# A change to a kernel

A Trainium2 kernel in raw Bass. Each change is traced through the code before it is run; then its result is given, and at the end why.

## The inputs

From the reference program:

~~~python
kernel_name = 'mk_recurrent_d2_jaxref_r8_d0f701'
~~~

The reference program's inputs, by name, type and shape:

~~~text
L0_attn_q: float32 [2, 1024, 256]
L0_attn_Wq: float32 [256, 2048]
L0_attn_bq: float32 [2048]
L0_attn_Wk: float32 [256, 128]
L0_attn_bk: float32 [128]
L0_attn_Wv: float32 [256, 128]
L0_attn_bv: float32 [128]
L0_attn_Wo: float32 [2048, 256]
L0_attn_bo: float32 [256]
L0_ffn_router_weight: float32 [64, 256]
L0_ffn_e_bias: float32 [64]
L0_ffn_w_gate: float32 [64, 256, 88]
L0_ffn_w_up: float32 [64, 256, 88]
L0_ffn_w_down: float32 [64, 88, 256]
L0_ffn_sh_gate: float32 [256, 88]
L0_ffn_sh_up: float32 [256, 88]
L0_ffn_sh_down: float32 [88, 256]
L1_attn_weight_qkv: float32 [384, 256]
L1_attn_weight_proj: float32 [256, 256]
L1_ffn_w_fc: float32 [1024, 256]
L1_ffn_w_proj: float32 [256, 1024]
~~~

## The kernel

This version passes the check below. Parts that the changes do not touch are left out, as marked.

~~~python
from contextlib import ExitStack
import concourse.bass as bass
from concourse import mybir
F32 = mybir.dt.float32
F16 = mybir.dt.float16
I32 = mybir.dt.int32
I16 = mybir.dt.int16
ACT = mybir.ActivationFunctionType
ALU = mybir.AluOpType
AX = mybir.AxisListType
P = 128
BATCH, SEQ, D = 2, 1024, 256
NTOK = BATCH * SEQ
NT = NTOK // P
KH = D // P
HQ, DH = 16, 128
NE, FF, TOPK, GROUPS, TOPG = 64, 88, 8, 8, 4
PER_G = NE // GROUPS
# ... lines 19 to 21 left out
REP1 = NH1 // NKV1
GS1 = (REP1 + 2) * HD1
QKV1 = NKV1 * GS1
FF1 = 4 * D
# ... lines 26 to 29 left out
NG = NE // GE
# ... lines 31 to 33 left out
A_BITS, A_BASE = 0x0FF0, 0x0F00
XR = 8
WG = 2
# ... lines 37 to 64 stand in the diff
KV1 = NKV1 * HD1
LAST = NP - 1
AHEAD = 3
WSCALE = 256.0
QKV_PARTS = ((slice(0, REP1 * HD1), WSCALE * 0.5 / HD1 ** 0.5), (slice(REP1 * HD1, GS1), WSCALE))
def build(nc, q, router, Wkv, Wo, shared, sd, wgu_d, wdn_d, wqkv, wpo, wpo4, wfc, wpj, out):
    x_v = q.rearrange("p (t d) -> p t d", d=D)
    out_v = out.rearrange("b (t p) d -> p (b t) d", p=P)
    tok_d = nc.dram_tensor("tok_d", (NTOK + P, D + NE), F32, kind="Internal").ap()
# ... lines 74 to 76 left out
    with ExitStack() as ctx:
# ... lines 78 to 82 left out
        def bk_(i):
            return two[i // 2][:, (i % 2) * 512:(i % 2) * 512 + 512]
        x = sb("x", [P, NT, D])
        xr = sb("xr", [P, NT, D + NE])
        xn, s_sig = xr[:, :, 0:D], xr[:, :, D:D + NE]
# ... lines 88 to 90 left out
        wfcT = sb("wfcT", [P, KH, FF1], F16)
        wpjT = sb("wpjT", [P, FF1 // P, D], F16)
        wqT_hi = sb("wqT_hi", [P, KH, QKV1], F16)
        wqT_lo = sb("wqT_lo", [P, KH, QKV1], F16)
        wpoT = sb("wpoT", [P, KH, D])
        wpoS = [sb(f"wpoS{i}", [P, D]) for i in range(2)]
        WoS = sb("WoS", [P, D])
        router_s = sb("router_s", [P, KH * NE + NE])
        rwT = router_s[:, 0:KH * NE].rearrange("p (k e) -> p k e", k=KH)
        eb_b = router_s[:, KH * NE:KH * NE + NE]
        shared_s = sb("shared_s", [P, 2 * KH * FF + D])
        sgu = shared_s[:, 0:2 * KH * FF].rearrange("p (m k f) -> p m k f", m=2, k=KH)
        bo_b = shared_s[:, 2 * KH * FF:2 * KH * FF + D]
# ... lines 104 to 115 left out
        gwv = sb("gwv", [P, 2])
        thr = sb("thr", [P, 2])
        nthr = sb("nthr", [P, 2])
# ... lines 119 to 125 left out
        idxE = sb("idxE", [P, NE], I32)
        nmax = sb("nmax", [P, NT])
        rsum = sb("rsum", [P, NT])
        rinv = sb("rinv", [P, NT])
# ... lines 130 to 138 stand in the diff
        F = sb("F", [P, 14848])
        zero = F[:, 0:ZW0]
        def f_te(at):
            return F[:, at:at + 1024].rearrange("p (t e) -> p t e", t=NT)
# ... lines 143 to 158 left out
        Wk_s, Wv_s = [Wkv_s[:, 256 * i:256 * i + 256].rearrange("p (k n) -> p k n", k=KH) for i in range(2)]
# ... lines 160 to 163 left out
        sdn = F[0:FF, 14402:14658]
# ... lines 165 to 169 left out
        wfc_s, wpj_s = F[:, 0:2048], F[:, 2048:4096]
        wqkv_s = F[:, 4096:4864].rearrange("p (k n) -> p k n", k=KH)
        wpo4_s = F[:, 10752:11776]
        tern_tmp = F[:, 8704:10752]
        acc1 = F[:, 10752:14848].rearrange("p (t d) -> p t d", t=NT)
        oT = [F[:, 8128 + UW * i:8128 + UW * i + UW] for i in range(2)]
        at = [0]
        def l1(n):
            at[0] += n
            assert at[0] <= 10752, at
            return F[:, at[0] - n:at[0]]
        xh = [l1(GT * D).rearrange("p (q d) -> p q d", q=GT) for _ in range(2)]
        xT_hi, xT_lo = [l1(GT * D // 2).bitcast(F16).rearrange("p (k n) -> p k n", k=KH) for _ in range(2)]
# ... lines 183 to 185 left out
        pr = l1(D).rearrange("p (g r d) -> p g r d", r=REP1, d=HD1)
# ... lines 187 to 194 left out
        wgu = [w[:, 0:704].rearrange("p (e k n) -> p e k n", e=WG, k=KH) for w in ring]
        wdn = [w[0:FF, 704:1216].rearrange("p (e n) -> p e n", e=WG) for w in ring]
        xg = [W[:, 3648 + 320 * r:3968 + 320 * r] for r in range(7)] + [F[:, 7808:8128]]
        xgT = [W[:, 5888 + 256 * r:6144 + 256 * r].rearrange("p (k n) -> p k n", k=KH) for r in range(2)]
        hT = [W[0:FF, 6400 + 128 * r:6528 + 128 * r] for r in range(2)]
        eth = [W[:, 6656 + 128 * r:6656 + 128 * r + FF] for r in range(2)]
# ... lines 201 to 222 left out
        ld_w1 = sem("ld_w1")
        ld_wo = sem("ld_wo")
        ld_w2 = sem("ld_w2")
        ld_sh = sem("ld_sh")
        ld_e = [sem(f"ld_e{r}") for r in range(WR)]
        consts, ident_ready, zero_ready = sem("consts"), sem("ident_ready"), sem("zero_ready")
        pool_seq = sem("pool_seq")
        wos_done = sem("wos_done")
# ... lines 231 to 238 left out
        kv_ps, kv_ready, vt_ps, v_hi_ready, v_ready, gsum_ready, gw_ps, gw_ready, tern_ready, wq_hi_ready, wq_lo_ready = [sem(n) for n in (
# ... lines 240 to 243 left out
        sgu_ps, stanh_ready, shT_ready, sdn_ps, sy_ready, acc_init = [sem(n) for n in (
# ... lines 245 to 266 left out
        def heads(a):
            return a.unsqueeze(2).to_broadcast([P, NKV1, REP1, HD1])
# ... lines 269 to 276 left out
        def q_cols(w, cols):
            return w[:, :, :].rearrange("p k (g c) -> p (k g) c", c=GS1)[:, :, cols]
        def root_cols(p):
            return slice(0 if p + 2 < NP else 2 * GT, 3 * GT if p >= 0 else 2 * GT)
        block = ctx.enter_context(nc.Block())
        @block.sync
        def _(sp):
            for c in range(4):
                sp.dma_start(x[:, 4 * c:4 * c + 4, :], x_v[:, 4 * c:4 * c + 4, :]).then_inc(ld_x[c], 16)
                if c == 0:
                    sp.dma_start(router_s[:, :], router).then_inc(ld_w0, 16)
            sp.dma_start(Wkv_s, Wkv).then_inc(ld_kv, 16)
            sp.dma_start(A[:, 4096:8192], Wo).then_inc(ld_wo, 16)
            def clear(i):
                sp.dma_start(acc_d[i].rearrange("(p t) d -> p (t d)", p=P).rearrange("p (r z) -> p r z", z=ZW0),
                             zero.unsqueeze(1).to_broadcast([P, (NTOK + P) * D // P // ZW0, ZW0])).then_inc(acc_init, 16)
            def load_experts(g):
                r = g % WR
                sp.dma_start(ring[r][:, 0:704], wgu_d[g]).then_inc(ld_e[r], 16)
                sp.dma_start(ring[r][0:FF, 704:1216], wdn_d[g]).then_inc(ld_e[r], 16)
            sp.wait_ge(zero_ready, 1)
            clear(0)
            for h in range(2):
                sp.wait_ge(xn_ready, HT * h + HT)
                sp.wait_ge(sig_ready, h + 1)
                sp.dma_start(tok_v[:, HT * h:HT * h + HT, :], xr[:, HT * h:HT * h + HT, :]).then_inc(xn_stored, 16)
                if h == 0:
                    sp.dma_start(tok_d[NTOK:NTOK + P, :], xr[:, 0, :]).then_inc(xn_stored, 16)
                    sp.dma_start(shared_s[:, :], shared).then_inc(ld_sh, 16)
                    sp.dma_start(sdn, sd).then_inc(ld_sh, 16)
# ... lines 307 to 309 left out
            for g in range(2, WR):
                load_experts(g)
# ... lines 312 to 328 stand in the diff
            sp.wait_ge(y_ps, NE)
            sp.wait_ge(y_added[0], 16 * (NE // 2))
            load_acc(0, 0)
            load_acc(0, 1)
            sp.wait_ge(y_added[1], 16 * (NE // 2))
# ... lines 334 to 338 left out
            for p in range(NP):
                if p < LAST:
                    sp.wait_ge(out_ready, p + 1)
                for q_ in range(GT):
                    t = p + NP * q_
                    if p == LAST:
                        sp.wait_ge(out_last, q_ + 1)
                    sp.dma_start(out_v[:, t, :], x[:, t, :]).then_inc(out_stored, 16)
            sp.wait_ge(out_stored, 16 * NT)
        @block.gpsimd
        def _(pool):
            step = [0]
            def then(ins):
                step[0] += 1
                ins.then_inc(pool_seq, 1)
                pool.wait_ge(pool_seq, step[0])
# ... lines 355 to 366 left out
            then(pool.affine_select(out=before16[:, :], in_=before16[:, :], compare_op=ALU.is_gt, fill=-1.0,
# ... lines 368 to 372 left out
            def root(c):
                cols = slice(4 * c, 4 * c + 4)
                pool.wait_ge(ln1_var, c + 1)
                pool.tensor_tensor(rstd[:, cols], lnv[:, cols], expo[:, 0:4], ALU.pow).then_inc(ln1_pow, 1)
# ... lines 377 to 422 left out
            def add_shared(p):
                pool.tensor_tensor(pair(tot, p), pair(tot, p), pair(xn, p), ALU.add).then_inc(acc_ready, 1)
# ... lines 425 to 428 left out
            def add_gated(p):
# ... lines 430 to 433 left out
                pool.tensor_tensor(pair(x, p), pair(x, p), tg[p % 2], ALU.add).then_inc(x1_ready, 1)
            def weigh(p):
# ... lines 436 to 438 left out
                pool.tensor_tensor(tdv.rearrange("p (g r d) -> p g r d", r=REP1, d=HD1), heads(dkv[:, :, HD1:2 * HD1]),
                                   td[:, :].rearrange("p (g r) -> p g r", r=REP1).unsqueeze(3)
                                   .to_broadcast([P, NKV1, REP1, HD1]), ALU.mult).then_inc(tdv_ready, 1)
            def finish(p):
                pool.wait_ge(s1_used, GT * p + GT)
                pool.tensor_tensor(pair(x, p), pair(x, p), zu, ALU.add).then_inc(out_ready, 1)
# ... lines 445 to 470 left out
        def _(sc):
            step = [0]
            def then(ins):
                step[0] += 1
                ins.then_inc(act, 1)
                sc.wait_ge(act, step[0])
# ... lines 477 to 479 left out
            sc.activation(warm[:, :], warm[:, :], ACT.Tanh)
            def norm(t):
                sc.wait_ge(rstd_ready, t // 4 + 1)
                sc.activation(xn[:, t, :], x[:, t, :], ACT.Identity, bias=nmr[:, t:t + 1], scale=rstd[:, t:t + 1])\
                    .then_inc(xn_ready, 1)
            def take_xT(t):
                sc.wait_ge(xT_ps, t + 1)
                sc.activation(xT[:, t, :, :], bk_(t % 2)[:, 0:D].rearrange("p (k n) -> p k n", k=KH), ACT.Copy)\
                    .then_inc(xT_ready, 1)
            def take_tanh(h):
                sc.wait_ge(logits_ps, h + 1)
                sc.activation(s_sig[:, HT * h:HT * h + HT, :], bk_(2 + h).rearrange("p (t e) -> p t e", t=HT), ACT.Tanh,
                              scale=0.5).then_inc(tanh_ready, 1)
            def sigmoid(h):
                sc.wait_ge(sc_ready, h + 1)
                sc.activation(s_sig[:, HT * h:HT * h + HT, :], s_sig[:, HT * h:HT * h + HT, :], ACT.Copy, bias=0.5, scale=0.5)\
# ... lines 496 to 507 left out
            def take_k(c):
                sc.wait_ge(kv_ps, 2 * c + 1)
                sc.activation(kT[:, 512 * c:512 * c + 512], bk_(4 + 2 * (c % 2)), ACT.Identity, bias=bks[:, 0:1],
                              scale=1.0 / DH).then_inc(kv_ready, 1)
            def take_vT(c):
                sc.wait_ge(kv_ps, 2 * c + 2)
                sc.activation(vT[:, 512 * c:512 * c + 512], bk_(5 + 2 * (c % 2)), ACT.Identity, bias=bvc, scale=1.0)\
                    .then_inc(kv_ready, 1)
            def take_v(c):
                sc.wait_ge(vt_ps, c + 1)
                sc.activation(v_hi[:, 4 * c:4 * c + 4, :], bk_(c % 2).rearrange("p (t d) -> p t d", t=4), ACT.Copy)\
                    .then_inc(v_hi_ready, 1)
            def number(g, t0, t1):
                sc.wait_ge(hot_a_ready, g + 1)
                for t in range(t0, t1):
                    sc.activation(hot_a[:, t], hot_a[:, t], ACT.Copy, scale=tid[:, t:t + 1]).then_inc(tid_ready, 1)
# ... lines 524 to 534 left out
            number(0, 0, ACT_T // 2)
            take_vT(3)
            number(0, ACT_T // 2, ACT_T)
# ... lines 538 to 554 stand in the diff
                sc.activation(v_i[:, 1], pos(1).rearrange("p (e t) -> p t e", t=NT), ACT.Copy).then_inc(pos_act, 1)
                sc.activation(v_i[:, 2:4], bk_(0).rearrange("p (g e t) -> p g t e", g=2, t=NT), ACT.Copy).then_inc(pos_act, 1)
            def exps(t):
                sc.wait_ge(nmax_ready, t + 1)
                if t >= 2:
                    sc.wait_ge(pT_ps, 2 * (t - 1))
                sc.activation(probs[t % 2], two[2][:, :], ACT.Exp, bias=nmax[:, t:t + 1], scale=1.0,
                              accum_out=rsum[:, t:t + 1]).then_inc(probs_ready, 1)
            def high_probs(t, h):
                sc.wait_ge(pT_ps, 2 * t + h + 1)
                if t >= 2:
                    sc.wait_ge(o_ps, t // 2)
                sc.activation(pT_hi[:, 4 * h:4 * h + 4, P * (t % 2):P * (t % 2) + P], bk_(0).rearrange("p (i j) -> p i j", i=4), ACT.Copy)\
                    .then_inc(pT_hi_ready, 1)
            def take_oT(u):
                sc.wait_ge(o_ps, u + 1)
                if u >= 2:
                    sc.wait_ge(wo_ps, 2 * u - 2)
# ... lines 573 to 585 stand in the diff
                    sc.wait_ge(gu_ps, n - 1)
                sc.activation(xgT[n % 2], bk_(2)[:, 0:D].rearrange("p (k n) -> p k n", k=KH), ACT.Copy)\
                    .then_inc(xgT_ready, 1)
            def take_h(n):
# ... lines 590 to 592 left out
                sc.activation(hT[n % 2], hT_bank[n % 2], ACT.Copy).then_inc(hT_ready, 1)
            turn(0)
            for n in range(NE):
                if n + 1 < NE:
                    turn(n + 1)
                sc.wait_ge(gu_ps, n + 1)
                if n >= 2:
                    sc.wait_ge(h_ready, n - 1)
                sc.activation(eth[n % 2], gu[n % 2][:, 0:FF], ACT.Tanh, scale=0.5).then_inc(gtanh_ready, 1)
                if n:
# ... lines 603 to 613 stand in the diff
                if n in NUMBER_AT:
# ... lines 615 to 621 stand in the diff
                                      accum_out=gsum[:, m:m + 1]).then_inc(gsum_ready, 1)
                        sc.wait_ge(gsum_ready, m + 1)
                if n == SUM_AT:
# ... lines 625 to 631 stand in the diff
            take_h(NE - 1)
            take_oT(NT // 2 - 1)
            sc.activation(warm[:, :], warm[:, :], ACT.Gelu)
            def gate(p):
# ... lines 636 to 641 left out
                elif p > 2:
                    sc.wait_ge(x1_ready, p - 2)
                for q_ in range(GT):
                    t = p + NP * q_
                    sc.activation(tg[p % 2][:, q_, :], tot[:, t, :], ACT.Tanh, scale=half_rden[:, t:t + 1]).then_inc(gate_ready, 1)
            def high_x(p):
# ... lines 648 to 651 left out
                sc.activation(xT_hi, bk_(0).rearrange("p (k n) -> p k n", k=KH), ACT.Copy).then_inc(xT_hi_ready, 1)
            def take_kv(p):
# ... lines 654 to 658 left out
                sc.activation(kv0[p % 2], old, ACT.Copy, scale=kvscale[p % 2][:, 0:1])
                sc.activation(own[p % 2][:, 0], old[:, :, HD1:2 * HD1], ACT.Copy, scale=kvscale[p % 2][:, 0:1])\
                    .then_inc(kv_ready1, 1)
            def gelu(p, j):
                n = FC * p + j
                sc.wait_ge(fc_ps, n + 1)
                sc.activation(fc_bank(n), fc_bank(n), ACT.Gelu, scale=gwv[:, 0:1]).then_inc(gelu_ready, 1)
                sc.wait_ge(gelu_ready, n + 1)
            def high(p, j):
                if p >= 2:
                    sc.wait_ge(z_ps, p - 1)
                sc.activation(hiT[p % 2][:, 512 * j:512 * j + 512], fc_bank(FC * p + j), ACT.Copy).then_inc(hi_ready, 1)
# ... lines 671 to 680 left out
            def half_tanh(p):
# ... lines 682 to 684 left out
                sc.activation(td[:, :], dif[:, :], ACT.Tanh, scale=kvscale[p % 2][:, 1:2]).then_inc(td_ready, 1)
            def take_attT(p):
                sc.wait_ge(attT_ps, p + 1)
                sc.activation(attT, bk_(6)[:, 0:3 * P].rearrange("p (k n) -> p k n", k=3), ACT.Copy).then_inc(attT_ready, 1)
            def gate2(p):
# ... lines 690 to 692 left out
                for q_ in range(GT):
                    sc.activation(tz[:, q_, :], z_bank(q_)[:, 0:D], ACT.Tanh, scale=zhalf[p % 2][:, q_:q_ + 1])\
# ... lines 695 to 715 left out
        def _(ve):
            step = [0]
            def mark(ins):
                step[0] += 1
                ins.then_inc(dve, 1)
                return step[0]
            def then(ins):
                ve.wait_ge(dve, mark(ins))
            def inverse(c):
                cols = slice(4 * c, 4 * c + 4)
                y = rstd[:, cols]
# ... lines 727 to 729 left out
                else:
                    ve.wait_ge(ln1_pow, c)
                    then(ve.tensor_tensor(lnt[:, cols], y, y, ALU.mult))
                    then(ve.scalar_tensor_tensor(out=lnt[:, cols], in0=lnt[:, cols], scalar=-0.5, in1=lnv[:, cols], op0=ALU.mult,
                                                 op1=ALU.mult))
                    then(ve.scalar_tensor_tensor(out=y, in0=lnt[:, cols], scalar=1.5, in1=y, op0=ALU.add, op1=ALU.mult))
                ve.scalar_tensor_tensor(out=nmr[:, cols], in0=mv[:, cols, 0], scalar=-1.0, in1=y, op0=ALU.mult, op1=ALU.mult)\
                    .then_inc(rstd_ready, 1)
            for c in range(4):
# ... lines 739 to 747 left out
                ve.tensor_scalar(lnv[:, 4 * c:4 * c + 4], mv[:, 4 * c:4 * c + 4, 1], EPS_LN, None, ALU.add).then_inc(ln1_var, 1)
            ve.wait_ge(ld_w0, 16)
            ve.tensor_scalar(eb_b, eb_b, 2.0, 1.0, ALU.mult, ALU.add).then_inc(bks_ready, 1)
            ve.wait_ge(ld_kv, 16)
            ve.tensor_scalar(bks[:, :], bkc, 1.0 / DH, None, ALU.mult).then_inc(bks_ready, 1)
# ... lines 753 to 764 stand in the diff
                ts = slice(HT * h, HT * h + HT)
                ve.wait_ge(tanh_ready, h + 1)
                ve.wait_ge(bks_ready, 2)
                ve.tensor_tensor(s_sc[:, ts, :], s_sig[:, ts, :], eb_b.unsqueeze(1).to_broadcast([P, HT, NE]), ALU.add)\
# ... lines 769 to 784 left out
                then(ve.tensor_tensor(gsp[:, ts, 0:GROUPS], t_hi3.rearrange("p (t g) j -> p t (g j)", t=HT),
                                      t_lo3.rearrange("p (t g) j -> p t (g j)", t=HT), ALU.add))
# ... lines 787 to 798 left out
                then(ve.tensor_scalar(flat(s_masked[:, ts, :]), flat(s_masked[:, ts, :]), 0.0, None, ALU.add))
# ... lines 800 to 805 left out
            def select(g0, g1):
                es = slice(GE * g0, GE * g1)
                then(ve.tensor_scalar(sel16[:, es, :], s_rep[:, :, es].rearrange("p t e -> p e t"), BIG / 2, None, ALU.is_ge))
                ve.tensor_tensor_scan(cum16[:, es, :].rearrange("p e t -> p (e t)"), keep16[:, es, :].rearrange("p e t -> p (e t)"),
                                      sel16[:, es, :].rearrange("p e t -> p (e t)"), 0.0, ALU.mult, ALU.add).then_inc(sel_ready, 1)
# ... lines 811 to 813 left out
            def low_v(c):
                ve.wait_ge(v_hi_ready, c + 1)
                ve.tensor_tensor(v_lo[:, 4 * c:4 * c + 4, :], bk_(c % 2).rearrange("p (t d) -> p t d", t=4),
                                 v_hi[:, 4 * c:4 * c + 4, :], ALU.subtract).then_inc(v_ready, 1)
            def head_sum(i):
                if i == 0:
                    ve.wait_ge(ld_wo, 16)
                cols = slice(D // 4 * i, D // 4 * i + D // 4)
                ve.tensor_reduce(WoS[:, cols], Wo_s.rearrange("p h n -> p n h")[:, cols, :], AX.X, ALU.add).then_inc(wos_done, 1)
# ... lines 823 to 825 left out
            def take_projected(t):
                ve.wait_ge(wo_ps, t - t % 2 + 2)
                u = ORDER[t]
                then(ve.scalar_tensor_tensor(out=s0[:, u, :], in0=bk_(1)[:, D * (1 - t % 2):D * (1 - t % 2) + D], scalar=rinv[:, t:t + 1], in1=bo_b,
                                             op0=ALU.mult, op1=ALU.add))
                ve.tensor_scalar(s0[:, u, :], s0[:, u, :], rden[:, u:u + 1], None, ALU.mult).then_inc(s0_ready, 1)
            def low_probs(t, h):
                ve.wait_ge(pT_hi_ready, 2 * t + h + 1)
                cols = slice(P * (t % 2), P * (t % 2) + P)
                ve.tensor_tensor(pT_lo[:, 4 * h:4 * h + 4, cols], bk_(0).rearrange("p (i j) -> p i j", i=4),
                                 pT_hi[:, 4 * h:4 * h + 4, cols], ALU.subtract).then_inc(pT_lo_ready, 1)
# ... lines 837 to 855 stand in the diff
                mark(ve.tensor_scalar(flat_g(a_i), flat_g(v_i[:, g]), A_BITS, None, ALU.bitwise_and))
                then(ve.tensor_scalar(flat_g(b_i), flat_g(v_i[:, g]), SB - 1, None, ALU.bitwise_and))
# ... lines 858 to 879 left out
            def spread_slots(g):
# ... lines 881 to 883 left out
                then(ve.tensor_reduce(slotR[:, :], slot_m, AX.X, ALU.add))
# ... lines 885 to 887 left out
            def take_indices(g):
                ve.wait_ge(idx_ps, g + 1)
                got = slot_out(g)[:, 0:GE]
                then(ve.tensor_scalar(empty[:, :], got, 0.5, trash[:, 0:1], ALU.is_lt, ALU.mult))
                ve.scalar_tensor_tensor(out=idxE[:, GE * g:GE * g + GE], in0=got, scalar=-1.0, in1=empty[:, :],
                                        op0=ALU.add, op1=ALU.add).then_inc(idxE_ready, 1)
# ... lines 894 to 896 left out
            hot_high(0)
            hot_low(0, SB)
# ... lines 899 to 918 stand in the diff
                then(ve.reciprocal(rden[:, :], den[:, :]))
                ve.tensor_scalar(half_rden[:, :], rden[:, :], 0.5, None, ALU.mult).then_inc(den_ready, 1)
# ... lines 921 to 931 left out
            def thresholds():
                ve.wait_ge(gw_ready, 1)
                mark(ve.tensor_scalar(gwc[:, :], gwv[:, 1:2], 0.5 / FF1, None, ALU.mult))
# ... lines 935 to 955 stand in the diff
                ve.wait_ge(gtanh_ready, n + 1)
                if n >= 2:
                    ve.wait_ge(hT_ps, n - 1)
                then(ve.scalar_tensor_tensor(out=h[n % 2], in0=eth[n % 2], scalar=1.0, in1=gu[n % 2][:, 0:FF],
                                             op0=ALU.add, op1=ALU.mult))
                ve.tensor_tensor(h[n % 2], h[n % 2], gu[n % 2][:, FF:2 * FF], ALU.mult).then_inc(h_ready, 1)
                if n >= 2:
                    put(n - 2)
                if n in PRODUCT_AT:
                    shared_product(PRODUCT_AT[n])
                if n in HOT_AT:
                    later_table(*HOT_AT[n])
                if n in SPREAD_AT:
# ... lines 969 to 976 stand in the diff
                    top(0)
                for step_ in beside(n):
                    attention_step(*step_)
# ... lines 980 to 988 stand in the diff
                ve.wait_ge(cs_ps, 1)
                ve.memset(wpj2[:, :, D:D + 1], 1.0)
                ve.scalar_tensor_tensor(out=wpj2[:, :, 0:D], in0=wpjT[:, :, :], scalar=float(FF1),
                                        in1=bk_(2)[:, 0:D].unsqueeze(1).to_broadcast([P, FF1 // P, D]), op0=ALU.mult,
                                        op1=ALU.subtract).then_inc(wpj2_ready, 1)
            def newton(p):
# ... lines 995 to 999 left out
                then(ve.scalar_tensor_tensor(out=y, in0=t_, scalar=1.5, in1=y, op0=ALU.add, op1=ALU.mult))
            def first_total(p):
                ve.wait_ge(acc_ld[p], 32)
                then(ve.tensor_tensor(pair(tot, p), pair(tot, p), pair(acc1, p), ALU.add))
                ve.tensor_tensor(pair(tot, p), pair(tot, p), pair(xn, p), ALU.add).then_inc(tot_first, 1)
# ... lines 1005 to 1007 left out
            def first_sum():
                ve.wait_ge(silu_first, 1)
                ve.tensor_tensor(pair(x, 0), pair(x, 0), tg[0], ALU.add).then_inc(x1_first, 1)
            def silu(p):
# ... lines 1012 to 1014 left out
                ve.scalar_tensor_tensor(out=tg[p % 2], in0=tg[p % 2], scalar=1.0, in1=pair(s0, p), op0=ALU.add, op1=ALU.mult)\
                    .then_inc(silu_ready if p >= 2 else silu_first, 1)
            def moments(p):
# ... lines 1018 to 1028 left out
                mark(ve.tensor_scalar(nv[:, 0:GT], var, EPS_LN, None, ALU.add))
                ve.wait_ge(dve, step[0])
                ins = ve.tensor_scalar(nv[:, GT:2 * GT], var, 1.0 + EPS_Q, EPS_Q * EPS_LN, ALU.mult, ALU.add)
# ... lines 1032 to 1036 left out
            def normalise(p):
                if p >= 2:
                    ve.wait_ge(xT1_ps, p - 1)
                for q_ in range(GT):
                    ve.tensor_scalar(xh[p % 2][:, q_, :], x[:, p + NP * q_, :], mv1[:, q_, 0:1], ny[:, GT + q_:GT + q_ + 1],
                                     ALU.subtract, ALU.mult).then_inc(xh_ready, 1)
# ... lines 1043 to 1051 left out
            def products(p):
                new = bk_(1)[:, 0:QKV1].rearrange("p (g c) -> p g c", g=NKV1)
                scale = kvscale[p % 2][:, 1:2]
# ... lines 1055 to 1059 left out
                ve.scalar_tensor_tensor(out=own[p % 2][:, 1], in0=new[:, :, GS1 - HD1:GS1], scalar=scale,
                                        in1=own[p % 2][:, 0], op0=ALU.mult, op1=ALU.add).then_inc(own_ready, 1)
# ... lines 1062 to 1064 left out
            def score_difference(p):
                ve.wait_ge(prod_ready, p + 1)
                ve.tensor_reduce(dif[:, :].rearrange("p (g r) -> p g r", r=REP1), pr, AX.X, ALU.add).then_inc(dif_ready, 1)
            def low(p, j):
# ... lines 1069 to 1073 left out
                cols = slice(512 * j, 512 * j + 512)
                ve.tensor_tensor(loT[p % 2][:, cols], fc_bank(n), hiT[p % 2][:, cols], ALU.subtract).then_inc(lo_ready, 1)
            def sum_squares(p):
# ... lines 1077 to 1079 left out
                ve.tensor_reduce(sq1, sq.rearrange("p (j t b) -> p t j b", j=FC, b=2), AX.XY, ALU.add).then_inc(sqsum_ready, 1)
            def spreads(p):
# ... lines 1082 to 1086 left out
                ve.scalar_tensor_tensor(out=nv[:, 2 * GT:3 * GT], in0=st3[:, 1, :], scalar=EPS_Q, in1=msq[:, :],
                                        op0=ALU.add, op1=ALU.subtract).then_inc(v_in, 1)
# ... lines 1089 to 1093 left out
            def silu2(p):
                if p:
                    ve.wait_ge(out_ready, p)
                for q_ in range(GT):
                    ve.wait_ge(ztanh_ready, GT * p + q_ + 1)
                    ve.scalar_tensor_tensor(out=zu[:, q_, :], in0=tz[:, q_, :], scalar=1.0, in1=z_bank(q_)[:, 0:D],
                                            op0=ALU.add, op1=ALU.mult).then_inc(zu_ready, 1)
# ... lines 1101 to 1157 left out
        def _(pe):
            pe.wait_ge(ident_ready, 1)
            def logits(t):
                pe.wait_ge(xT_ready, t + 1)
                for k in range(KH):
                    ins = pe.matmul(bk_(2 + t // 8)[:, NE * (t % 8):NE * (t % 8) + NE], xT[:, t, k, :], rwT[:, k, :],
                                    start=(k == 0), stop=(k == KH - 1))
                if t % 8 == 7:
                    ins.then_inc(logits_ps, 1)
            for t in range(NT):
# ... lines 1168 to 1170 left out
                for k in range(KH):
# ... lines 1172 to 1179 left out
            def turn_v(c):
# ... lines 1181 to 1183 left out
                for t in range(4):
                    at = P * (4 * c + t)
                    ins = pe.transpose(bk_(c % 2)[:, P * t:P * t + P], vT[:, at:at + P], ident[:, :])
                ins.then_inc(vt_ps, 1)
            def keys(c):
                if c >= 2:
                    pe.wait_ge(kv_ready, 2 * (c - 1) - 1)
                for k in range(KH):
                    ins = pe.matmul(bk_(4 + 2 * (c % 2)), Wk_s[:, k, :], xT[:, 4 * c:4 * c + 4, k, :], start=(k == 0),
                                    stop=(k == KH - 1))
                ins.then_inc(kv_ps, 1)
            def values(c):
                if c >= 2:
                    pe.wait_ge(kv_ready, 2 * (c - 1))
                for k in range(KH):
# ... lines 1199 to 1211 stand in the diff
                if 2 * c + j:
# ... lines 1213 to 1219 stand in the diff
                es = slice(GE * g0, GE * g1)
                out_ = bk_(0) if g1 - g0 == 2 else pos(g0)
                pe.matmul(out_, before16[:, :], sel16[:, es, :].rearrange("p e t -> p (e t)"), start=True, stop=False)
# ... lines 1223 to 1249 left out
            pe.wait_ge(kv_ready, 8)
            slots(0)
            indices(0)
# ... lines 1253 to 1259 stand in the diff
                positions(1, 2)
                positions(2, 4).then_inc(pos_ps, 1)
            def score(t):
                if t:
                    pe.wait_ge(probs_ready, t)
                else:
                    pe.wait_ge(shT_ready, NT // SC)
                for h in range(2):
                    at = (ORDER[t] // NP) * SEQ + 512 * h
                    rows = slice(P * ORDER[t], P * ORDER[t] + P)
                    ins = pe.matmul(two[2][:, 512 * h:512 * h + 512], vT[:, rows], kT[:, at:at + 512],
# ... lines 1271 to 1279 left out
                    ins = pe.transpose(bk_(0)[:, P * i:P * i + P], probs[t % 2][:, 512 * h + P * i:512 * h + P * i + P],
                                       ident[:, :])
                ins.then_inc(pT_ps, 1)
# ... lines 1283 to 1289 stand in the diff
                pe.wait_ge(pT_lo_ready, 4 * u + 4)
                if u:
                    pe.wait_ge(s0_ready, 2 * u)
# ... lines 1293 to 1299 left out
                ins.then_inc(o_ps, 1)
            def attention_step(t, step):
# ... lines 1302 to 1314 stand in the diff
                pe.wait_ge(xg_ld[n % XR], 16 * (n // XR + 1))
                if n:
                    pe.wait_ge(xgT_ready, n)
                for k in range(KH):
# ... lines 1319 to 1321 left out
            def up(n):
                pe.wait_ge(xgT_ready, n + 1)
                r = (n // WG) % WR
                pe.wait_ge(ld_e[r], 32 * (n // WG // WR + 1))
                if n >= 2:
                    pe.wait_ge(hT_ready, n - 1)
                for k in range(KH):
                    ins = pe.matmul(gu[n % 2], xgT[n % 2][:, k, :],
                                    wgu[r][:, n % WG, k, :], start=(k == 0), stop=(k == KH - 1))
# ... lines 1331 to 1334 left out
            def down(n):
# ... lines 1336 to 1338 left out
                pe.matmul(bk_(3)[:, 0:D], hT[n % 2], wdn[(n // WG) % WR][:, n % WG, :], start=True, stop=True)\
# ... lines 1340 to 1342 left out
            for n in range(NE):
                if n + 1 < NE:
# ... lines 1345 to 1348 left out
                if n == SUM_AT:
                    pe.wait_ge(gsum_ready, 2)
                    pe.wait_ge(y_ready, n - 2)
                    pe.matmul(bk_(3)[:, 0:2], ones[:, :], gsum[:, :], start=True, stop=True).then_inc(gw_ps, 1)
                    pe.wait_ge(gw_ready, 1)
                if n >= 2:
                    down(n - 2)
                if n == POS_AT:
                    later_positions()
                    pe.wait_ge(pos_act, 2)
# ... lines 1359 to 1365 stand in the diff
                    indices(TURN_AT[n])
                if n == START - 1:
                    score(0)
                for step_ in beside(n):
                    attention_step(*step_)
# ... lines 1371 to 1377 stand in the diff
            ins.then_inc(cs_ps, 1)
            project0(NT - 2)
            project0(NT - 1)
            def turn_x(p):
# ... lines 1382 to 1384 left out
                for q_ in range(GT):
                    for k in range(KH):
                        at = PW * k + P * q_
                        ins = pe.transpose(bk_(0)[:, at:at + P], xh[p % 2][:, q_, P * k:P * k + P], ident[:, :])
                ins.then_inc(xT1_ps, 1)
            def qkv(p):
# ... lines 1391 to 1393 left out
                for q_, cols, width in ((1, slice(0, QKV1), GS1), (0, slice(QKV1, 512), 2 * HD1)):
                    i = 0
                    for k in range(KH):
                        for part, w in ((xT_hi, wqT_hi), (xT_lo, wqT_hi), (xT_hi, wqT_lo)):
                            rhs = w[:, k, :].rearrange("p (g c) -> p g c", c=GS1)[:, :, GS1 - width:GS1]
                            ins = pe.matmul(bk_(1)[:, cols], part[:, k, P * q_:P * q_ + P], rhs, start=(i == 0), stop=(i == 5))
                            i += 1
                ins.then_inc(qkv_ps, 1)
            def fc(p, j):
# ... lines 1403 to 1406 left out
                for c in (2 * j, 2 * j + 1):
                    to = fc_bank(n)[:, PW * (c % 2):PW * (c % 2) + PW]
                    for i, (k, part) in enumerate((k, part) for k in range(KH) for part in (xT_hi, xT_lo)):
                        ins = pe.matmul(to, wfcT[:, k, P * c:P * c + P], part[:, k, :], start=(i == 0), stop=(i == 3))
                ins.then_inc(fc_ps, 1)
            def turn_att(p):
# ... lines 1413 to 1417 left out
                for k in range(KH):
                    ins = pe.transpose(bk_(6)[:, P + P * k:2 * P + P * k], tdv[:, P * k:P * k + P], ident[:, :])
                ins.then_inc(attT_ps, 1)
            def project(p):
# ... lines 1422 to 1426 left out
                for k in range(KH):
                    ins = pe.matmul(bk_(6)[:, D:2 * D], attT[:, 1 + k, :], wpoT[:, k, :], start=False, stop=(k == KH - 1))
                ins.then_inc(s1_ps, 1)
            def down1(p, j):
# ... lines 1431 to 1434 left out
                for q_ in range(GT):
                    for c in (2 * j, 2 * j + 1):
                        at = PW * c + P * q_
# ... lines 1438 to 1471 left out
def lay_out(inputs):
# ... lines 1473 to 1477 left out
    return {
# ... lines 1479 to 1486 left out
        "wpo4": _np.tile(a["L1_attn_weight_proj"].T.reshape(NKV1, REP1, HD1, D).transpose(0, 2, 1, 3).reshape(KV1, REP1 * D),
# ... lines 1488 to 1505 left out
~~~

## The check

Each version is built for the chip and then run in the instruction-level simulator with its race detector on. The run must end, and the outputs must be finite and agree with the reference within bounds. A version can fail by a data race, a semaphore race, a deadlock, NaN or inf, wrong values, a read of memory that it has not written, or a refusal by the build. The simulator fills memory that was never written with NaN and refuses most reads of bytes that still belong to an earlier tile. The race detector takes semaphore waits and drains, with what follows from them, as order. Queue order serves between TensorE's matmuls and transposes, except in the row-tile case below; on another engine it does not order a compute instruction's write after an earlier compute instruction's read, whatever the distance. It also counts as data races, when nothing orders them, two engines on one PSUM bank and 32-partition quadrant, reads included; two matmuls from different row tiles of one tiling mode into one bank and quadrant; and two Pool instructions in which different Q7 cores both read or both write the same 16 partitions, the cores being counted from each operand's start partition. A wait on an engine's compute instruction covers its earlier compute instructions. Most reads of SBUF or PSUM bytes last written under another tensor's name are refused, padding included.

## Change 1, to the kernel above

~~~diff
--- before.py
+++ after.py
@@ -37,28 +37,32 @@
 WR = 5
 YS = 4
 STEPS = 4
-START = 17
+START, END = 15, 62
 BESIDE = NT * STEPS
 ACT_T = 8
-SUM_AT, TERN_AT = 34, (38, 44, 50, 56)
+SUM_AT, TERN_AT = 34, (37, 39, 42, 44, 47, 49, 52, 54)
 ZW0 = 544
 SC = 4
-DOWN_AT = {1: (0, 0), 2: (0, 1), 5: (1, 0), 6: (1, 1), 9: (2, 0), 10: (2, 1), 13: (3, 0), 14: (3, 1)}
-UP_AT = {3: 1, 7: 2, 11: 3}
-PRODUCT_AT = {4: 1, 8: 2, 12: 3}
-POS_AT = 1
-HOT_AT = {2: (1, 0), 3: (1, 1), 4: (1, 2), 7: (2, 0), 8: (2, 1), 9: (2, 2), 13: (3, 0), 14: (3, 1), 15: (3, 2)}
-NUMBER_AT = {2: (1, 0), 3: (1, 1), 7: (2, 0), 8: (2, 1), 13: (3, 0), 14: (3, 1)}
-SLOTS_AT, SPREAD_AT, TURN_AT, TAKE_AT = {6: 1, 12: 2, 17: 3}, {7: 1, 13: 2, 18: 3}, {8: 1, 14: 2, 19: 3}, {9: 1, 15: 2, 20: 3}
-DEN_AT, WEIGH_AT = 10, (18, 20, 22, 24)
+UP_AT = {0: (0, 0), 1: (0, 1), 3: (1, 0), 4: (1, 1), 6: (2, 0), 7: (2, 1), 9: (3, 0), 10: (3, 1)}
+GATE_AT = {1: 0, 4: 1, 7: 2, 10: 3}
+PRODUCT_AT = {2: 0, 5: 1, 8: 2, 11: 3}
+DOWN_AT = {3: (0, 0), 4: (0, 1), 6: (1, 0), 7: (1, 1), 9: (2, 0), 10: (2, 1), 12: (3, 0), 13: (3, 1)}
+OUT_AT = {4: (0, 0), 5: (0, 1), 7: (1, 0), 8: (1, 1), 10: (2, 0), 11: (2, 1), 13: (3, 0), 14: (3, 1)}
+POS_AT = 0
+HOT_AT = {1: (1, 0), 3: (1, 1), 4: (1, 2), 7: (2, 0), 9: (2, 1), 10: (2, 2), 13: (3, 0), 14: (3, 1), 15: (3, 2)}
+NUMBER_AT = {2: (1, 0), 3: (1, 1), 8: (2, 0), 9: (2, 1), 14: (3, 0), 15: (3, 1)}
+SLOTS_AT, SPREAD_AT, TURN_AT, TAKE_AT = {5: 1, 11: 2, 16: 3}, {6: 1, 12: 2, 17: 3}, {7: 1, 13: 2, 18: 3}, {8: 1, 14: 2, 19: 3}
+HEADS_AT = (16, 18, 20, 21)
+PICK_AT, DEN_AT, WEIGH_AT = 6, 19, (22, 23, 25, 27)
+W1_AT, W2_AT = (9, 10, 11, 12), (14, 15, 16, 17)
 NP = NT // 2
 GT = 2
-WAT = 41
+WAT, LOW_AT = 46, (47, 51, 57)
 ORDER = [NP * b + 2 * p + i for p in range(NP // 2) for b in range(BATCH) for i in range(2)]
 UW = 2 * P
 def beside(n):
-    done, now = (n - START) * BESIDE // (NE - START), (n + 1 - START) * BESIDE // (NE - START)
-    return [(k // STEPS, k % STEPS) for k in range(max(done, 0), max(now, 0))]
+    done, now = [min(max(m - START, 0) * BESIDE // (END - START), BESIDE) for m in (n, n + 1)]
+    return [(k // STEPS, k % STEPS) for k in range(done, now)]
 FC = 4
 PW = GT * P
 ZW = D + 8
@@ -130,9 +134,7 @@
         A = sb("A", [P, 8192])
         xT = A[:, 0:4096].rearrange("p (t k n) -> p t k n", t=NT, k=KH)
         Wo_s = A[:, 4096:8192].rearrange("p (h n) -> p h n", h=HQ)
-        sh_t = [A[0:FF, 5632 + 512 * i:6144 + 512 * i] for i in range(2)]
-        sh_a = A[0:FF, 6656:7168]
-        sh_h = [A[0:FF, 7168 + 512 * i:7680 + 512 * i] for i in range(2)]
+        sh_t, sh_h = [[A[0:FF, 1024 * c + 512 * i:1024 * c + 512 * i + 512] for c in range(NT // SC)] for i in range(2)]
         probs = [A[:, 1024 * i:1024 * i + 1024] for i in range(2)]
         pT_hi, pT_lo = [A[:, 2048 + 1024 * i:3072 + 1024 * i].bitcast(F16).rearrange("p (i j) -> p i j", i=8) for i in range(2)]
         s0 = A[:, 4096:8192].rearrange("p (t d) -> p t d", t=NT)
@@ -312,17 +314,22 @@
             for g in range(WR, NE // WG):
                 sp.wait_ge(y_ps, WG * (g - WR + 1))
                 load_experts(g)
-                if g - WR in (9, 11):
-                    m = (g - WR - 9) // 2
-                    if m == 0:
+                if g - WR in W1_AT:
+                    m, c = divmod(W1_AT.index(g - WR), 2)
+                    if g - WR == W1_AT[0]:
                         sp.wait_ge(acc_init, 2 * 16)
                         sp.wait_ge(den_ready, 1)
-                    sp.dma_start((wfc_s, wpj_s)[m], (wfc, wpj)[m]).then_inc(ld_w1, 16)
-                if g - WR == 13:
+                    for cols in (slice(FF1 * c, FF1 * c + FF1 // 2), slice(FF1 * c + FF1 // 2, FF1 * c + FF1)):
+                        sp.dma_start((wfc_s, wpj_s)[m][:, cols], (wfc, wpj)[m][:, cols]).then_inc(ld_w1, 16)
+                if g - WR == W2_AT[0]:
                     sp.wait_ge(slot_ps, NG)
                     sp.dma_start(wqkv_s.rearrange("p k n -> p (k n)"), wqkv).then_inc(ld_w2, 16)
+                if g - WR == W2_AT[1]:
                     sp.dma_start(wpoT[:, :, :].rearrange("p k n -> p (k n)"), wpo).then_inc(ld_w2, 16)
-                    sp.dma_start(wpo4_s, wpo4).then_inc(ld_w2, 16)
+                if g - WR in W2_AT[2:]:
+                    h = W2_AT[2:].index(g - WR)
+                    cols = slice(FF1 // 2 * h, FF1 // 2 * h + FF1 // 2)
+                    sp.dma_start(wpo4_s[:, cols], wpo4[:, cols]).then_inc(ld_w2, 16)
             def load_acc(i, p):
                 sp.dma_start(pair((tot, acc1)[i], p), acc_v[i][:, 0:NT, :].rearrange("p (s i) d -> p s i d", s=2)[:, :, p, :])\
                     .then_inc(acc_ld[p], 16)
@@ -538,17 +545,13 @@
             take_v(2)
             take_v(3)
             def shared_gate(c):
-                sc.wait_ge(sgu_ps, c + 1)
-                if c >= 2:
-                    sc.wait_ge(shT_ready, c - 1)
-                sc.activation(sh_t[c % 2], bk_(4)[0:FF, :], ACT.Tanh, scale=0.5).then_inc(stanh_ready, 1)
+                sc.wait_ge(sgu_ps, 2 * c + 1)
+                sc.activation(sh_t[c], bk_(4)[0:FF, :], ACT.Tanh, scale=0.5).then_inc(stanh_ready, 1)
             def shared_out(c, j):
                 sc.wait_ge(sdn_ps, 2 * c + j + 1)
                 t = SC * c + 2 * j
                 sc.activation(xn[:, t:t + 2, :], bk_(0).rearrange("p (t d) -> p t d", t=2), ACT.Copy, scale=0.5)\
                     .then_inc(sy_ready, 1)
-            sc.wait_ge(wos_done, 4)
-            shared_gate(0)
             sc.wait_ge(xn_stored, 3 * 16)
             def take_positions():
                 sc.wait_ge(pos_ps, 2)
@@ -573,13 +576,14 @@
                 sc.activation(oT[u % 2], bk_(1)[:, 0:UW], ACT.Copy).then_inc(oT_ready, 1)
             def attention_step(t, step):
                 if step == 0:
+                    high_probs(t, 0)
+                elif step == 1:
                     if t % 2 == 0 and t:
                         take_oT(t // 2 - 1)
-                    high_probs(t, 0)
                 elif step == 2:
                     high_probs(t, 1)
-                    if t + 1 < NT:
-                        exps(t + 1)
+                elif t + 1 < NT:
+                    exps(t + 1)
             def turn(n):
                 sc.wait_ge(xgT_ps, n + 1)
                 if n >= 2:
@@ -603,11 +607,11 @@
                     take_h(n - 1)
                 if n == POS_AT:
                     take_positions()
-                if n in DOWN_AT:
-                    shared_out(*DOWN_AT[n])
-                if n in UP_AT:
-                    shared_gate(UP_AT[n])
-                if n == START - 1:
+                if n in OUT_AT:
+                    shared_out(*OUT_AT[n])
+                if n in GATE_AT:
+                    shared_gate(GATE_AT[n])
+                if n == START:
                     exps(0)
                 for step_ in beside(n):
                     attention_step(*step_)
@@ -615,7 +619,7 @@
                     g, half = NUMBER_AT[n]
                     number(g, ACT_T // 2 * half, ACT_T // 2 * (half + 1))
                 if n == SUM_AT - 2:
-                    sc.wait_ge(ld_w1, 32)
+                    sc.wait_ge(ld_w1, 8 * 16)
                     sc.wait_ge(slot_ps, NG)
                     for m, w in enumerate((wfc_s, wpj_s)):
                         sc.activation(tern_tmp, w, ACT.Abs,
@@ -625,7 +629,7 @@
                     sc.wait_ge(gw_ps, 1)
                     sc.activation(gwv[:, :], bk_(3)[:, 0:2], ACT.Copy, scale=1.0 / (FF1 * D)).then_inc(gw_ready, 1)
                 if n == WAT:
-                    sc.wait_ge(ld_w2, 48)
+                    sc.wait_ge(ld_w2, 4 * 16)
                     for cols, scale in QKV_PARTS:
                         sc.activation(q_cols(wqT_hi, cols), q_cols(wqkv_s, cols), ACT.Copy, scale=scale).then_inc(wq_hi_ready, 1)
                     sc.activation(wpoT[:, :, :], wpoT[:, :, :], ACT.Copy, scale=0.5).then_inc(wpo_ready, 1)
@@ -753,12 +757,9 @@
             inverse(3)
             def shared_product(c):
                 ve.wait_ge(stanh_ready, c + 1)
-                if c:
-                    ve.wait_ge(shT_ready, c)
-                then(ve.scalar_tensor_tensor(out=sh_a, in0=sh_t[c % 2], scalar=1.0, in1=bk_(4)[0:FF, :], op0=ALU.add, op1=ALU.mult))
-                if c >= 2:
-                    ve.wait_ge(sdn_ps, 2 * (c - 1))
-                ve.tensor_tensor(sh_h[c % 2], sh_a, bk_(5)[0:FF, :], ALU.mult).then_inc(shT_ready, 1)
+                ve.wait_ge(sgu_ps, 2 * c + 2)
+                then(ve.scalar_tensor_tensor(out=sh_h[c], in0=sh_t[c], scalar=1.0, in1=bk_(4)[0:FF, :], op0=ALU.add, op1=ALU.mult))
+                ve.tensor_tensor(sh_h[c], sh_h[c], bk_(5)[0:FF, :], ALU.mult).then_inc(shT_ready, 1)
             def flat(a):
                 return a.rearrange("p t e -> p (t e)")
             def route(h):
@@ -837,19 +838,19 @@
             def attention_step(t, step):
                 if step == 0:
                     low_probs(t, 0)
+                    if t % 2 and t > 1:
+                        take_projected(t - 2)
                 elif step == 1:
                     if t + 1 < NT:
                         top(t + 1)
                 elif step == 2:
                     low_probs(t, 1)
-                    if t % 2 == 0 and t:
-                        take_projected(t - 2)
                 elif step == 3:
                     ve.wait_ge(probs_ready, t + 1)
                     then(ve.tensor_scalar(rsum[:, t:t + 1], rsum[:, t:t + 1], 2.0, None, ALU.mult))
                     then(ve.reciprocal(rinv[:, t:t + 1], rsum[:, t:t + 1]))
                     if t % 2 == 0 and t:
-                        take_projected(t - 1)
+                        take_projected(t - 2)
             def flat_g(a):
                 return a.rearrange("p t e -> p (t e)")
             def masks(g):
@@ -899,20 +900,17 @@
             number(0)
             low_v(0)
             low_v(1)
-            head_sum(0)
             spread_slots(0)
             take_indices(0)
             low_v(2)
             low_v(3)
-            for i in range(1, 4):
-                head_sum(i)
             select(1, NG)
             ve.wait_ge(ld_sh, 2 * 16)
             ve.tensor_scalar(bo_b, bo_b, 0.5, None, ALU.mult)
-            shared_product(0)
-            def weights_sum():
+            def chosen_weights():
                 ve.wait_ge(sig_ready, 2)
                 then(ve.scalar_tensor_tensor(out=s_w, in0=s_rep, scalar=BIG / 2, in1=s_sig, op0=ALU.is_ge, op1=ALU.mult))
+            def weights_sum():
                 then(ve.tensor_reduce(den[:, :], s_w, AX.X, ALU.add))
                 then(ve.tensor_scalar(den[:, :], den[:, :], 1e-20, None, ALU.add))
                 then(ve.tensor_scalar(den[:, :], den[:, :], 1.0 / ROUTE_SCALE, None, ALU.mult))
@@ -935,21 +933,23 @@
                 then(ve.tensor_scalar(thr[:, :], gwv[:, :], EPS_Q, 0.5, ALU.add, ALU.mult))
                 then(ve.tensor_scalar(nthr[:, :], thr[:, :], -1.0, None, ALU.mult))
             def ternarise(m, c):
-                w = (wfc_s, wpj_s)[m][:, FF1 * c:FF1 * c + FF1]
-                to = (wfcT, wpjT)[m][:, :, :].rearrange("p k n -> p (k n)")[:, FF1 * c:FF1 * c + FF1]
-                then(ve.tensor_scalar(tern_tmp[:, 0:FF1], w, nthr[:, m:m + 1], None, ALU.is_lt))
-                ins = ve.scalar_tensor_tensor(out=to, in0=w, scalar=thr[:, m:m + 1], in1=tern_tmp[:, 0:FF1], op0=ALU.is_gt,
-                                              op1=ALU.subtract)
-                ins.then_inc(tern_ready, 1)
-                ve.wait_ge(tern_ready, 2 * m + c + 1)
+                cols = slice(FF1 // 2 * c, FF1 // 2 * c + FF1 // 2)
+                w = (wfc_s, wpj_s)[m][:, cols]
+                to = (wfcT, wpjT)[m][:, :, :].rearrange("p k n -> p (k n)")[:, cols]
+                then(ve.tensor_scalar(tern_tmp[:, 0:FF1 // 2], w, nthr[:, m:m + 1], None, ALU.is_lt))
+                ve.scalar_tensor_tensor(out=to, in0=w, scalar=thr[:, m:m + 1], in1=tern_tmp[:, 0:FF1 // 2], op0=ALU.is_gt,
+                                        op1=ALU.subtract).then_inc(tern_ready, 1)
+                ve.wait_ge(tern_ready, 4 * m + c + 1)
+            by_head = wpo4_s.rearrange("p (r n) -> p n r", r=REP1)
             def low_weights():
                 ve.wait_ge(wq_hi_ready, 2)
                 for cols, scale in QKV_PARTS:
                     ve.scalar_tensor_tensor(out=q_cols(wqT_lo, cols), in0=q_cols(wqkv_s, cols), scalar=scale,
                                             in1=q_cols(wqT_hi, cols), op0=ALU.mult, op1=ALU.subtract).then_inc(wq_lo_ready, 1)
-                ve.wait_ge(ld_w2, 48)
-                by_head = wpo4_s.rearrange("p (r n) -> p n r", r=REP1)
+            def both_heads():
+                ve.wait_ge(ld_w2, 4 * 16)
                 ve.tensor_reduce(wpoS[0][0:KV1, :], by_head[0:KV1], AX.X, ALU.add).then_inc(wpo_ready, 1)
+            def own_heads():
                 then(ve.tensor_reduce(wpoS[1][KV1:2 * KV1, :], by_head[KV1:2 * KV1], AX.X, ALU.add))
                 ve.tensor_scalar(wpoS[1][KV1:2 * KV1, :], wpoS[1][KV1:2 * KV1, :], 0.5, None, ALU.mult).then_inc(wpo_ready, 1)
             for n in range(NE):
@@ -969,8 +969,12 @@
                     spread_slots(SPREAD_AT[n])
                 if n in TAKE_AT:
                     take_indices(TAKE_AT[n])
+                if n == PICK_AT:
+                    chosen_weights()
                 if n == DEN_AT:
                     weights_sum()
+                if n in HEADS_AT:
+                    head_sum(HEADS_AT.index(n))
                 if n in WEIGH_AT:
                     shared_weighed(4 * WEIGH_AT.index(n), 4 * WEIGH_AT.index(n) + 4)
                 if n == START - 1:
@@ -980,9 +984,13 @@
                 if n == SUM_AT + 2:
                     thresholds()
                 if n in TERN_AT:
-                    ternarise(*divmod(TERN_AT.index(n), 2))
-                if n == WAT + 1:
+                    ternarise(*divmod(TERN_AT.index(n), 4))
+                if n == LOW_AT[0]:
                     low_weights()
+                if n == LOW_AT[1]:
+                    both_heads()
+                if n == LOW_AT[2]:
+                    own_heads()
             for n in range(NE - 2, NE):
                 put(n)
             def centre_weights():
@@ -1199,13 +1207,12 @@
                     ins = pe.matmul(bk_(5 + 2 * (c % 2)), Wv_s[:, k, :], xT[:, 4 * c:4 * c + 4, k, :], start=(k == 0),
                                     stop=(k == KH - 1))
                 ins.then_inc(kv_ps, 1)
-            def shared_up(c):
+            def shared_up(c, m):
                 if c:
                     pe.wait_ge(shT_ready, c)
-                for m in range(2):
-                    for k in range(KH):
-                        ins = pe.matmul(bk_(4 + m)[0:FF, :], sgu[:, m, k, :], xT[:, SC * c:SC * c + SC, k, :], start=(k == 0),
-                                        stop=(k == KH - 1))
+                for k in range(KH):
+                    ins = pe.matmul(bk_(4 + m)[0:FF, :], sgu[:, m, k, :], xT[:, SC * c:SC * c + SC, k, :], start=(k == 0),
+                                    stop=(k == KH - 1))
                 ins.then_inc(sgu_ps, 1)
             def shared_down(c, j):
                 pe.wait_ge(shT_ready, c + 1)
@@ -1213,7 +1220,7 @@
                     pe.wait_ge(sy_ready, 2 * c + j)
                 for i in range(2):
                     at = P * (2 * j + i)
-                    ins = pe.matmul(bk_(0)[:, D * i:D * i + D], sh_h[c % 2][:, at:at + P], sdn, start=True,
+                    ins = pe.matmul(bk_(0)[:, D * i:D * i + D], sh_h[c][:, at:at + P], sdn, start=True,
                                     stop=True)
                 ins.then_inc(sdn_ps, 1)
             def positions(g0, g1):
@@ -1253,7 +1260,6 @@
             turn_v(2)
             turn_v(3)
             pe.wait_ge(ld_sh, 2 * 16)
-            shared_up(0)
             def later_positions():
                 pe.wait_ge(sel_ready, 2)
                 pe.wait_ge(v_ready, 4)
@@ -1283,7 +1289,7 @@
             def project0(t):
                 pe.wait_ge(oT_ready, t // 2 + 1)
                 if t == 0:
-                    pe.wait_ge(wos_done, 4)
+                    pe.wait_ge(wos_done, len(HEADS_AT))
                 pe.matmul(bk_(1)[:, D * (1 - t % 2):D * (1 - t % 2) + D], oT[t // 2 % 2][:, P * (t % 2):P * (t % 2) + P], WoS[:, :],
                           start=True, stop=True).then_inc(wo_ps, 1)
             def attend(u):
@@ -1302,13 +1308,13 @@
                 if step == 0:
                     turn_probs(t, 0)
                 elif step == 1:
-                    if t % 2 == 0 and t:
-                        project0(t - 2)
-                        project0(t - 1)
                     if t + 1 < NT:
                         score(t + 1)
                 elif step == 2:
                     turn_probs(t, 1)
+                    if t % 2 == 0 and t:
+                        project0(t - 2)
+                        project0(t - 1)
                 elif t % 2:
                     attend(t // 2)
             def turn(n):
@@ -1359,7 +1365,7 @@
                 if n in DOWN_AT:
                     shared_down(*DOWN_AT[n])
                 if n in UP_AT:
-                    shared_up(UP_AT[n])
+                    shared_up(*UP_AT[n])
                 if n in SLOTS_AT:
                     slots(SLOTS_AT[n])
                 if n in TURN_AT:
@@ -1371,7 +1377,7 @@
             turn_h(NE - 1)
             for n in range(NE - 2, NE):
                 down(n)
-            pe.wait_ge(tern_ready, 4)
+            pe.wait_ge(tern_ready, 8)
             pe.wait_ge(xgT_ready, NE)
             for c in range(FF1 // P):
                 ins = pe.matmul(bk_(2)[:, 0:D], ones16[:, :], wpjT[:, c, :], start=(c == 0), stop=(c == FF1 // P - 1))
~~~

### Trace

1. Hunks in order.
- Constants: `START, END = 15, 62`; new `GATE_AT`, `OUT_AT`, `HEADS_AT`, `PICK_AT`, `W1_AT`, `W2_AT`, `LOW_AT`; `UP_AT` becomes (c, m); eight `TERN_AT`; `beside` clamped.
- `sh_t[c]` = A[0:88, 1024c:1024c+512], `sh_h[c]` = the next 512 columns; `sh_a` goes.
- SP: `ld_w1` eight DMAs, `ld_w2` four.
- ACT `shared_gate` waits `sgu_ps >= 2c+1`; early `wos_done` wait and `shared_gate(0)` go.
- ACT `attention_step`: `take_oT` to step 1, `exps` to step 3; `OUT_AT`/`GATE_AT`; `exps(0)` at n == START; new `ld_w1`, `ld_w2` counts.
- DVE `shared_product` in place on `sh_h[c]`; `take_projected` moved; `head_sum` moved into the loop; `chosen_weights` split off `weights_sum`; `ternarise` in quarters; `low_weights` split.
- PE `shared_up(c, m)`; `shared_down` reads `sh_h[c]`; `project0` to step 2; `tern_ready >= 8`.

2. New buffers over `xT`. `xT` = A[:, 0:4096] with t, k, n: tile t holds columns 256t..256t+255. Chunk c (tiles 4c..4c+3) is columns 1024c..1024c+1023. So `sh_t[c]` covers tiles 4c, 4c+1 and `sh_h[c]` tiles 4c+2, 4c+3 of the very chunk `shared_up(c, m)` reads: `xT[:, SC * c:SC * c + SC, k, :]`.

3. Does `shared_gate(c)` write `sh_t[c]` before PE has finished with that chunk? `sgu_ps` counts: up(0,0) gives 1, up(0,1) gives 2, up(c,0) gives 2c+1, up(c,1) gives 2c+2. The gate waits `sc.wait_ge(sgu_ps, 2 * c + 1)`, which covers only m = 0. Then it writes A[0:88, 0:512] for c = 0, while `shared_up(0, 1)` at PE iteration 1 reads A[:, 0:1024]. Another wait must supply the order.

4. PE order in iteration n: turn(n+1), left-out lines 1345 to 1348 (not printed; `up` and `turn_h` have no other printed call site in the loop), `down(n-2)`, positions, `shared_down`, `shared_up`, slots, indices, attention. `shared_up(0,1)` comes near the end of iteration 1.
ACT iteration 1 before `shared_gate(0)`: `turn(2)` waits `xgT_ps >= 3`, raised by PE turn(2), at the head of PE iteration 1. `gu_ps >= 2` comes from up(1). `take_h(0)` has its waits left out. `take_positions` ran at n = 0 (`pos_ps`, PE iteration 0). `OUT_AT` has no key 1. All printed waits are met by PE instructions issued ahead of `shared_up(0,1)`; `up(1)` stands in the block above it or in an earlier iteration.

5. The reverse order. Does PE's `shared_up(0,1)` wait for the gate? With c = 0 it has no wait of its own. ACT increments after the gate are `tid_ready` and iteration 2's `xgT_ready >= 4`, needed by PE only for turn(4) and up(3), later than iteration 1. No edge runs in either direction between ACT's write to A[0:88, 0:512] and PE's read of it. Same for c = 1: gate at ACT n = 4 waits `sgu_ps >= 3`; `shared_out(0,0)` ahead of it waits `sdn_ps >= 1` (PE n = 3); `shared_up(1,1)` at PE n = 4 follows `shared_down(0,1)`, which waits `sy_ready >= 1`, an ACT increment before the gate. Again unordered, and here ACT tends to write tanh values into `xT` while PE is reading. The Trainium skill, "Trainium Architecture — The Big Picture", states that engines run in parallel and order only through semaphores. This is a data race on SBUF, first at n = 1.

6. `sh_h[c]` writes. `shared_product` waits `sgu_ps >= 2c+2`, after both reads of the chunk, and `stanh_ready >= c+1`. Closed by those lines. Earlier `keys`, `values`, `logits` reads of `xT` precede the `sgu_ps` increments on PE and are covered. Bank 4: ACT reads, DVE reads after `stanh_ready`; up(c+1, m) waits `shT_ready >= c+1`, the DVE's last read of banks 4, 5. Gate reads bank 4 while PE writes bank 5: distinct banks.

7. First use of bank 4/5 by up(0,0) at PE n = 0: `kv_ready >= 8` precedes it and covers the ACT reads of keys and values. Closed by that wait.

8. Bank 0. `later_positions` and `pos_act >= 2` at n = 0 precede `shared_down(0,0)` at PE n = 3. `shared_down(0,1)` at PE n = 4 waits `sy_ready >= 1` from ACT n = 4, which needs only PE's head of iteration 4. Last `shared_out(3,1)` at ACT n = 14 reads bank 0; `turn_probs(0,0)` at PE n = 15 writes it after `exps(0)` data, and `exps(0)` is later on ACT, so a `probs_ready` wait covers it; that wait lies in left-out lines.

9. `beside`: n = 15 gives k = 0 (64//47 = 1), n = 16 gives k = 1, n = 17 gives k = 2, 3 (192//47 = 4); n = 61 ends at 64; n = 62, 63 are empty. ACT runs `exps(0)` before `high_probs(0,0)` at n = 15; PE `score(0)` at n = 14 waits `shT_ready >= 4` (DVE n = 11). `probs[0]` overwrites `sh_h[0]`, read by PE at n = 3, 4, covered through `nmax_ready` and the score. `pT_hi`/`pT_lo` over `sh_h[2]`, `sh_h[3]` follow `pT_ps`, which comes after `shared_down(3,1)` at PE n = 13.

10. `project0(0)` at (t=2, step 2), k = 10: n = 22 gives 448//47 = 9 to 512//47 = 10, so k = 10 falls at n = 23. `head_sum` ends at DVE n = 21: `wos_done` reaches 4. `s0` aliases `Wo_s`; its first write, `take_projected(0)` at (2, 3), k = 11, falls at DVE n = 23, after the reads of n = 21. Any `then` between would order it, such as the `dve` wait of iteration 22. Closed by `then(ve.scalar_tensor_tensor(out=h[n % 2]...`. `take_projected(1)` at (3, 0), `take_projected(0)` at (2, 3); `attend(1)` at (3, 3) needs `s0_ready >= 2`: met.

11. DMA counts. `W1_AT` has four entries of two DMAs: 8 × 16, matching the wait; only the full count is awaited. g − WR = 12 needs `y_ps >= 26`, ahead of n = 32. `den_ready` at DVE n = 19 precedes g − WR = 9's loads. `ld_w2`: 1+1+2 = 4, waited at n = 46 and 51. `tern_ready` counts 4m+c+1 = 1..8 in order, columns 0..2047 covered.

12. Forecast. Counts and shapes agree and no wait cycle appears in the printed lines. The unordered pair of step 5, ACT's `shared_gate(0)` write of `sh_t[0]` against PE's `shared_up(0,1)` read of `xT`, is present on every schedule and comes at n = 1, before any wrong value could reach an output. The run is expected to fail by a data race.

Verdict before the run: it fails with a data race (chance of passing: 7 in 100).

### Result

The version failed with a data race.

~~~text
RaceCondition: Single-core race (core 0)
WRITE(A) without proper synchronization with prior op READ(A) which is PE instruction #133, but this WRITE is only synchronized with PE instructions through #132.
Prior Instruction I-4427 :  PE Matmult out=[dt.float32@two2_set+512:[[1024, 88], [1, 512]]] in=[dt.float32@A_set:[[8192, 128], [256, 4], [1, 128]], dt.float32@shared_s_set+176:[[608, 128], [1, 88]]] start_tensor_calc=True stop_tensor_calc=False tile_size=(128, 128) tile_position=(0, 0) 
Current Instruction I-1139 : ACT Activation wait:S[sgu_ps]>=1 out=[dt.float32@A_set:[[8192, 88], [1, 512]]] in=[dt.float32@two2_set:[[1024, 88], [1, 512]], 0, 0.5, 0] func=ActivationFunctionType.Tanh  update:S[stanh_ready]++1
~~~

## Trying a fix

Step 5 found it. The message's WRITE(A), waiting `sgu_ps` >= 1, is `shared_gate(0)`. PE #133 reads A with shared_s+176, the m = 1 weights of `shared_up(0, 1)`; the write is synchronized with PE only through #132. The gate must await both halves, for every c.

~~~diff
--- before.py
+++ after.py
@@ -546,5 +546,5 @@
             take_v(3)
             def shared_gate(c):
-                sc.wait_ge(sgu_ps, 2 * c + 1)
+                sc.wait_ge(sgu_ps, 2 * c + 2)
                 sc.activation(sh_t[c], bk_(4)[0:FF, :], ACT.Tanh, scale=0.5).then_inc(stanh_ready, 1)
             def shared_out(c, j):
~~~

Count 2c + 2 comes only after both reads of chunk c, so all four gates are ordered. The new risk is a wait cycle at n = 1, 4, 7, 10; there `shared_down` needs `sy_ready` only from the `shared_out` that ACT runs before the gate, and `shT_ready` is from earlier iterations. Left-out lines, notably where `s_w` lies between n = 6 and 19, may still hide a second fault. Chance of passing: 72 in 100.

The patched version deadlocked.

~~~text
DeadlockException: Deadlock detected!
simulate(): machine quiescent with 5 timeline(s) still parked — deadlock:
  Core 0: PE waits for ACT, ACT waits for PE.
  Core 0: PE is stuck at I-5187 (EventSemaphore, just before kernel.py:1345): gw_ready (Sem146) is 0 and must be >= 1. ACT I-1559 (Activation, kernel.py:630) would add 1, but comes 2 instructions after I-1556, where ACT is stuck.
  Core 0: ACT is stuck at I-1556 (EventSemaphore, just before kernel.py:570): pT_ps (Sem196) is 13 and must be >= 14. PE I-5197 (Matmult, kernel.py:1286) would add 1, but comes 8 instructions after I-5187, where PE is stuck; 18 more instructions would add to it.
  Core 0: SP is stuck at I-143 (DMACopy, kernel.py:297): y_ps (Sem181) is 32 and must be >= 34. PE I-5188 (Matmult, kernel.py:1345) would add 1, but comes 1 instruction after I-5187, where PE is stuck; 31 more instructions would add to it.
[cut]
~~~

### A second try, on top of the first

The first race no longer shows; a deadlock that it hid does. PE is stuck at n = `SUM_AT` = 34 before `down(32)`, waiting for `gw_ready` from ACT I-1559. With `START, END = 15, 62`, `beside(34)` covers k = 1216//47 = 25 up to 1280//47 = 27, exclusive: steps (6, 1) and (6, 2). ACT runs them before its `SUM_AT` block, and (6, 2) is `high_probs(6, 1)`, waiting for `pT_ps` >= 14 from `turn_probs(6, 1)`, which PE issues only after `gw_ready`. Before the change, n = 34 held only k = 23, step 3, empty on ACT. SP's wait for `y_ps` merely follows. ACT must raise `gw_ready` ahead of iteration 34's attention steps. Moving its block there holds for any spread of steps and keeps the new schedule, whereas another `SUM_AT` would shift its neighbours.

~~~diff
--- before.py
+++ after.py
@@ -612,4 +612,7 @@
                 if n in GATE_AT:
                     shared_gate(GATE_AT[n])
+                if n == SUM_AT:
+                    sc.wait_ge(gw_ps, 1)
+                    sc.activation(gwv[:, :], bk_(3)[:, 0:2], ACT.Copy, scale=1.0 / (FF1 * D)).then_inc(gw_ready, 1)
                 if n == START:
                     exps(0)
@@ -626,7 +629,4 @@
                                       accum_out=gsum[:, m:m + 1]).then_inc(gsum_ready, 1)
                         sc.wait_ge(gsum_ready, m + 1)
-                if n == SUM_AT:
-                    sc.wait_ge(gw_ps, 1)
-                    sc.activation(gwv[:, :], bk_(3)[:, 0:2], ACT.Copy, scale=1.0 / (FF1 * D)).then_inc(gw_ready, 1)
                 if n == WAT:
                     sc.wait_ge(ld_w2, 4 * 16)
~~~

At n = 34 ACT now waits for `gw_ps`, which PE raises before its own attention steps; `gsum_ready` comes from ACT n = 32 and `y_ready` >= 32 from DVE n = 33, so this cycle is broken. Order on bank 3 and all counts stay. The remaining risk lies after n = 34, in code the run has not reached: the later `wpo4_s` loads, quartered ternarising and the last attention steps, whose printed waits agree. Chance of passing: 77 in 100.

The patched version passed the check.

The run confirms both patches together in the simulator; nothing was run on a chip. Both faults are cured: each gate now writes only after both reads of its chunk, and ACT raises `gw_ready` before the attention steps of n = 34, which wait for PE. The second try's statement that `y_ready` >= 32 comes from DVE n = 33 rests on `put`, whose body is left out. Given up is the overlap of `shared_gate(c)`'s Tanh with `shared_up(c, 1)`. The DVE's own `sgu_ps` wait in `shared_product` now looks redundant, as `stanh_ready` carries that order. The first forecast placed the risk of a cycle at n = 1, 4, 7, 10; it came at n = 34.

## Why change 1 failed

The rule comes from the check, and the Trainium skill, "Trainium Architecture — The Big Picture", agrees: engines are ordered only by semaphores, so a write over bytes that another engine has yet to finish reading must be ordered after the last read, by a wait that covers it or by what follows from other waits. Before the change `sh_t` lay at columns 5632 and up, outside `xT`, and one increment followed both values of m.

The second rule is that a value which another engine awaits must be raised before any wait that depends on that engine's later work. What kept it before was only the spread of steps.

On a chip the same overlap could feed tanh values into the m = 1 matmul and give wrong results (not run).

The trace in hindsight. Steps 3 and 5 decided the race. Step 12 is false in saying that no wait cycle appears in the printed lines: step 9 had the arithmetic of `beside`, but did not carry it to n = `SUM_AT`, where PE stops for `gw_ready` ahead of its attention steps. The first run stopped at the race before reaching that cycle, and the second showed it.

Step 5's list of ACT increments after the gate is incomplete: it omits `stanh_ready`, `gtanh_ready` and `hT_ready`. Its conclusion holds. Step 4 placed `up(1)` from left-out lines and could not see the waits of `take_h(0)`; the first message shows that no such wait covered the read. Step 8 rested on an unprinted `probs_ready` wait. The c = 1 race of step 5 is the same fault, not reached in the first run; the wait in the patched version closes it for every c.

To carry over. When a scratch buffer is moved onto the bytes of an input and the reader of that input is split into several calls with an increment each, check that the first writer of the scratch is ordered after the last reader, by its own wait or through others, and not merely after the result it consumes. When steps are spread anew over a loop, recount which of them fall in an iteration where one engine stops for another.
